# A change to a kernel

A Trainium2 kernel in raw Bass. Each change is traced through the code before it is run; then its result is given, and at the end why.

## The inputs

The reference program's inputs, by name, type and shape:

~~~text
x: float32 [50000, 256]
src: int32 [12500]
dst: int32 [12500]
edge_attr_256: float32 [12500, 256]
L0_gnn_W1: float32 [256, 512]
L0_gnn_b1: float32 [512]
L0_gnn_bn_gamma: float32 [512]
L0_gnn_bn_beta: float32 [512]
L0_gnn_W2: float32 [512, 256]
L0_gnn_b2: float32 [256]
L0_gnn_ln_w: float32 [256]
L0_gnn_ln_b: float32 [256]
L0_gnn_gn_w: float32 [256]
L0_gnn_gn_b: float32 [256]
L0_gnn_gn_ms: float32 [256]
L1_gnn_W: float32 [256, 256]
L1_gnn_M: float32 [256, 256]
~~~

## The kernel

This version passes the check below. Parts that the changes do not touch are left out, as marked.

~~~python
# ... lines 1 to 7 stand in the diff
ALU = mybir.AluOpType
ACT = mybir.ActivationFunctionType
NODES, CH, HID, EDGES = 50000, 256, 512, 12500
P = 128
T = 3
TILES = NODES // P
GROUPS = TILES // T
REST = NODES - P * TILES
NG = GROUPS + 1
GC = P * T
TW = 4
WHOLE = TILES // TW
NW = WHOLE + 2
GW = P * TW
UW, RU = 24, 8
KC = CH // P
HC = HID // P
EP = P - 1
ET = -(-EDGES // EP)
EREST = EDGES - EP * (ET - 1)
# ... lines 28 to 33 stand in the diff
    k, u, r, n = at
    return k - lag, (u - lag) % n, r + (u - lag) // n, n
def ring(at, size):
    k, u, r, n = at
    assert n % size == 0
    return u % size, r * (n // size) + u // size
def is_int(k):
    return isinstance(k, int)
def inside(at, n):
    return not is_int(at[0]) or 0 <= at[0] < n
def after(eng, sem, count):
    if not is_int(count) or count > 0:
        eng.wait_ge(sem, count)
# ... lines 47 to 57 left out
def wide_shape(k):
    if not is_int(k) or k < WHOLE:
        return P, TW
    return (P, TILES - WHOLE * TW) if k == WHOLE else (REST, 1)
# ... lines 62 to 64 left out
def wide_rows(table, k):
    if is_int(k) and k == NW - 1:
        return table[P * TILES:NODES, :].rearrange("(p t) c -> p t c", t=1)
    n = wide_shape(k)[1]
# ... lines 69 to 81 stand in the diff
        step((k, k % unroll, k // unroll, unroll))
GU, EU = 8, 6
EH = EU // 2
AHEAD = 12
def mixed_rounds(eng, group, edge, group_flush, edge_flush):
    def one_round(i):
        for u in range(GU):
            group(back((i * GU + u, u, i, GU), -AHEAD))
            if u % 4 < 3:
                e = u // 4 * 3 + u % 4
                edge((i * EU + e, e, i, EU))
    full = NG // GU
# ... lines 94 to 101 left out
    for j in range(max(len(left), len(tiles))):
        for kind, k in left[j:j + 1] + tiles[j:j + 1]:
            if kind == "g":
                group((k, k % GU, k // GU, GU))
            else:
# ... lines 107 to 113 stand in the diff
    sorted_src = nc.dram_tensor("sorted_src", (ST * P, 1), I32, kind="Internal").ap()
# ... lines 115 to 127 stand in the diff
            phase.append(nc.alloc_semaphore(name))
            return phase[-1]
# ... lines 130 to 133 left out
        bank = [ctx.enter_context(nc.psum_tensor(f"bank{i}", [P, 512], FP32)) for i in range(2)]
        pair = [ctx.enter_context(nc.psum_tensor(f"pair{i}", [P, 2, 512], FP32)) for i in range(3)]
        ident = sb("ident", [P, P])
# ... lines 137 to 145 left out
        Ws = sb("Ws", [P, KC, CH])
# ... lines 147 to 150 left out
        unsorted = sb("unsorted", [1, 1], I32)
        index = sb("index", [P, ET, 4], I32)
# ... lines 153 to 158 stand in the diff
        bnA = sb("bnA", [P, HC])
# ... lines 160 to 165 stand in the diff
        b2v, lnwv, lnbv, gnwv, gnbv, gnmsv = (vec[:, 12 + 2 * i:14 + 2 * i] for i in range(6))
        def dst_columns(t):
            return dst_table[bass.ds(t * P, P)].rearrange("(a n) -> a n", a=1).broadcast_to([P, P])
# ... lines 169 to 171 left out
        consts = sem("consts")
        pool_consts = sem("pool_consts")
        ident_zero = sem("ident_zero")
# ... lines 175 to 180 stand in the diff
        idx_chain = sem("idx_chain")
# ... lines 182 to 209 left out
        ea_in = [sem(f"ea_in{s}") for s in range(EU)]
# ... lines 211 to 217 stand in the diff
        evar_done = sem("evar_done")
# ... lines 219 to 236 left out
        GH = 4
        with ExitStack() as scope, nc.Block() as block:
            zeros = sb("zeros", [P, 512], scope=scope)
            vec_rows = sb("vec_rows", [24, P], scope=scope)
            dst_f = sb("dst_f", [P, ET], scope=scope)
            last_of = sb("last_of", [P, ET], scope=scope)
# ... lines 243 to 248 stand in the diff
            next_rows = sb("next_rows", [ET, P], I32, scope=scope)
            rows_f = sb("rows_f", [ET, 3, P], scope=scope)
            src_f = sb("src_f", [P, ET], scope=scope)
# ... lines 252 to 271 left out
            hr = sb("hr", [P, GH, T, CA], scope=scope)
# ... lines 273 to 276 left out
            e_d = sb("e_d", [P, EU, CH], scope=scope)
# ... lines 278 to 284 left out
            idx = sb("idx", [P, EU, 4], I32, scope=scope)
# ... lines 286 to 292 left out
            def _(sp):
# ... lines 294 to 301 left out
                def edge(at):
# ... lines 303 to 315 left out
                    if inside(at, ET):
# ... lines 317 to 319 left out
                        sp.dma_start(sum_table[bass.ds(t * P, P), :], e_tot[:, s, 0:CH]).then_inc(sum_out[s], 16)
                group((0, 0, 0, GU))
                sp.wait_ge(pads, 1)
                full = EP * (ET - 1)
                for tile, table, shift in ((src_rows, src, 0), (dst_rows, dst, 0), (next_rows, dst, 1)):
                    sp.dma_start(tile[0:ET - 1, 1:P],
# ... lines 326 to 334 stand in the diff
                unsorted_sp = sp.value_load(unsorted[0:1, 0:1], min_val=0, max_val=1)
# ... lines 336 to 348 left out
                sp.dma_start(W1s[:], W1.rearrange("(k p) n -> p k n", p=P)).then_inc(split_loaded, 16)
# ... lines 350 to 360 stand in the diff
                             ).then_inc(ids_in, 16)
                sp.dma_start(ids[0:REST, (NW - 1) * TW:(NW - 1) * TW + 1], id_table[P * TILES:NODES, :]).then_inc(ids_in, 16)
# ... lines 363 to 366 left out
            def _(pool):
# ... lines 368 to 381 left out
                def edge(at):
# ... lines 383 to 387 left out
                    pool.indirect_dma_start(e_s[:, s, :], None, x[:, :],
                                            bass.IndirectOffsetOnAxis(ap=idx[:, s, 0:1], axis=0),
                                            bounds_check=NODES - 1, oob_is_err=False).then_inc(sd_in[s], 16)
# ... lines 391 to 394 left out
                    pool.indirect_dma_start(e_d[:, s, :], None, x[:, :],
                                            bass.IndirectOffsetOnAxis(ap=idx[:, s, 1:2], axis=0),
                                            bounds_check=NODES - 1, oob_is_err=False).then_inc(sd_in[s], 16)
                    if is_int(t) and t == 0:
                        pool.wait_ge(ids_clear, 32)
                    pool.indirect_dma_start(id_table[:, :],
# ... lines 401 to 406 stand in the diff
                                   pattern=[[-1, P]], channel_multiplier=1).then_inc(ident_made, 1)
                pool.iota(edge_id[:], [[P, ET]], base=0, channel_multiplier=1).then_inc(pool_consts, 1)
                pool.wait_ge(flag_made, 1)
                with pool.If(pool.value_load(unsorted[0:1, 0:1], min_val=0, max_val=1) > 0):
                    pool.iota(order_i[:], [[1, CW]], base=0, channel_multiplier=0).then_inc(pool_consts, 1)
                    pool.memset(edge_pairs[:], NO_ROW).then_inc(pairs_clear, 1)
                    pool.wait_ge(pairs_clear, 1)
                    full = P * (ST - 1)
# ... lines 415 to 535 left out
            def _(dve):
# ... lines 537 to 571 left out
                def edge(at):
# ... lines 573 to 625 left out
                    if inside(six, ET):
# ... lines 627 to 630 left out
                        dve.scalar_tensor_tensor(out=e_q[:, s, 0:CH + 1], in0=e_tot[:, s, 0:CH + 1],
                                                 scalar=once_last[:, bass.ds(t, 1)], in1=e_hd[:, s, 0:CH + 1], op0=ALU.mult,
# ... lines 633 to 640 stand in the diff
                dve.memset(zeros[:], 0.0).then_inc(consts, 1)
# ... lines 642 to 647 left out
                dve.reduce_max(falls[:, P:P + 1], falls[:, 1:P], axis=mybir.AxisListType.X).then_inc(falls_made, 1)
                dve.wait_ge(falls_turned, 1)
                dve.reduce_max(any_fall[:], pair[1][0:1, 1, 0:ET], axis=mybir.AxisListType.X).then_inc(falls_made, 1)
# ... lines 651 to 708 left out
                dve.tensor_scalar(key_tmp[:], last_of[:], -float(NO_ROW), float(NO_ROW), ALU.mult,
                                  ALU.add).then_inc(idx_chain, 1)
                dve.wait_ge(idx_chain, 4)
                dve.tensor_tensor(key_tmp[:], key_tmp[:], dst_f[:], ALU.add).then_inc(idx_chain, 1)
                dve.wait_ge(idx_chain, 5)
                dve.tensor_copy(index[:, :, 2], key_tmp[:])
                dve.wait_ge(pool_consts, 1)
# ... lines 716 to 721 stand in the diff
                                         op0=ALU.mult, op1=ALU.mult).then_inc(index_made, 1)
# ... lines 723 to 737 left out
            def _(pe):
# ... lines 739 to 781 left out
                pe.transpose(pair[1][0:1, 1, 0:ET], falls[:, P:P + 1], ident[0:ET, 0:ET]).then_inc(falls_turned, 1)
                pe.wait_ge(falls_made, 3)
                pe.wait_ge(rows_float, 1)
                for j in range(3):
                    pe.transpose(pair[1][:, 0, j * P:j * P + ET], rows_f[:, j, :], ident[0:ET, 0:ET])
                pe.matmul(pair[1][:, 1, 0:ET], rows_f[:, 1, P - 1:P].broadcast_to([ET, P]), ident[0:ET, 0:ET],
                          start=True, stop=True).then_inc(turned, 1)
# ... lines 789 to 794 stand in the diff
# ... lines 795 to 800 left out
        N = float(NODES)
        bn_ready = sem("bn_ready")
# ... lines 803 to 808 stand in the diff
        y_stays = sb("y_stays", [P, KEPT, KC, GW], scope=kept)
        def stays(k):
            return is_int(k) and k < KEPT
        x2_in = [sem(f"x2_in{s}") for s in range(NU)]
# ... lines 813 to 821 stand in the diff
        t2_made = sem("t2_made")
# ... lines 823 to 830 left out
        yst_done = sem("yst_done")
        hT_ps, z_ps, y_ps = pair[0], [pair[1][:, 0, :], pair[1][:, 1, :], pair[2][:, 0, :], pair[2][:, 1, :]], bank
        with ExitStack() as scope, nc.Block() as block:
            xr = sb("xr2", [P, NU, TW, CH], scope=scope)
            ar = sb("ar2", [P, AU, TW, CH], scope=scope)
            hr = sb("hr2", [P, AU, TW, CH], scope=scope)
# ... lines 837 to 842 left out
# ... lines 843 to 850 stand in the diff
                return y_stays[:, k, :, :] if stays(k) else yr[:, s, :, :]
            @block.sync
            def _(sp):
                def step(at):
                    if inside(at, NW):
                        k = at[0]
                        s, used = ring(at, NU)
                        p, n = wide_shape(k)
                        if is_int(k) and k < KEPT + NU:
                            after(sp, h2n_done, k - NU + 1)
                        else:
                            after(sp, xh_out[s], 16 * (used - KEPT // NU))
                        sp.dma_start(xbuf(k, s)[0:p, 0:n, :], wide_rows(x, k)).then_inc(x2_in[s], 16)
                    three = back(at, 3)
                    if inside(three, NW) and not stays(three[0]):
                        k = three[0]
                        s, _ = ring(three, NU)
                        p, n = wide_shape(k)
                        sp.wait_ge(xh2_done, k + 1)
                        sp.dma_start(wide_rows(xh_table, k), xr[0:p, s, 0:n, :]).then_inc(xh_out[s], 16)
                    six = back(at, 6)
                    if inside(six, NW) and not stays(six[0]):
                        k = six[0]
                        s, _ = ring(six, AU)
                        n = wide_columns(k)
# ... lines 876 to 921 stand in the diff
# ... lines 922 to 972 left out
                def step(at):
                    keep_y(back(at, 2))
                    keep_high(back(at, -1))
                    pieces = norm(back(at, -2))
                    for m in range(HC):
                        hidden(at, m)
                        for piece in (pieces[0:2], pieces[2:4], [], [])[m]:
                            piece()
# ... lines 981 to 995 left out
            def _(dve):
# ... lines 997 to 1017 left out
                def stats(at, c):
# ... lines 1019 to 1025 left out
                    one = dve.bn_stats(yst[:, c, bass.ds(k, 1), :].rearrange("p a b -> p (a b)"),
# ... lines 1027 to 1032 stand in the diff
                    k = at[0]
# ... lines 1034 to 1038 left out
                def low(at, m):
# ... lines 1040 to 1045 left out
                    dve.tensor_tensor(rL[:, s, m, 0:n], r32[:, m, 0:n], rH[:, s, m, 0:n].bitcast(FP32),
                                      ALU.subtract).then_inc(rl_kept, 1)
                def step(at):
                    stats(back(at, 2), 0)
                    keep_low(back(at, -1))
                    stats(back(at, 2), 1)
                    high(at, 0)
                    low(at, 0)
                    high(at, 1)
                    low(at, 1)
                    add(back(at, -2))
                    high(at, 2)
# ... lines 1058 to 1063 stand in the diff
                    ins.then_inc(c0, 1)
                    dve.wait_ge(c0, count[0])
# ... lines 1066 to 1088 left out
                link(dve.reciprocal(small[:, 6, :], small[:, 4, :]))
                link(dve.tensor_tensor(bnA[:], small[:, 6, :], gammav, ALU.mult))
# ... lines 1091 to 1097 stand in the diff
                    if not inside(at, NW):
# ... lines 1099 to 1108 left out
                    last.then_inc(t2_made, 1)
# ... lines 1110 to 1138 left out
                def step(at):
                    first = is_int(at[0]) and at[0] == 0
                    if not first:
                        turn(back(at, -1))
                    for m in range(HC):
                        hidden(at, m)
                        if first and m == 1:
                            turn(back(at, -1))
                        output(back(at, 1), m)
# ... lines 1148 to 1168 left out
        mu_in = sem("mu_in")
# ... lines 1170 to 1178 left out
        row = [small[:, i, 0:2] for i in range(16)]
# ... lines 1180 to 1182 left out
        def skipped(s):
# ... lines 1184 to 1190 stand in the diff
        g_done = sem("g_done")
        gt_made = sem("gt_made")
        x1_done = sem("x1_done")
# ... lines 1194 to 1203 left out
        early_in = sem("early_in")
# ... lines 1205 to 1211 left out
        with ExitStack() as scope, nc.Block() as block:
# ... lines 1213 to 1215 left out
            x1r = sb("x1r", [P, RU, TW, CH], scope=scope)
# ... lines 1217 to 1219 left out
            slot = sb("slot", [P, UW // RU, RU * TW], I32, scope=scope)
# ... lines 1221 to 1230 left out
            def _(sp):
                def load(at):
# ... lines 1233 to 1238 left out
                    if not (is_int(k) and k < RL):
                        sp.wait_ge(x1_done, k - RL + 1)
                        sp.wait_ge(g_done, k - RL + 1)
# ... lines 1242 to 1254 stand in the diff
                    late = back(at, 8)
                    if inside(late, NW):
                        k = late[0]
                        s, _ = ring(late, OL)
                        p, n = wide_shape(k)
                        sp.wait_ge(o_done, k + 1)
                        sp.dma_start(wide_rows(out, k), orr[0:p, s, 0:n, :]).then_inc(o_out[s], 16)
                for k in range(KEPT, RL):
# ... lines 1263 to 1269 stand in the diff
            @block.gpsimd
            def _(pool):
                def set_slots(r, part):
                    first = r * UW + part * RU
                    if is_int(r) and first >= NW:
                        return
# ... lines 1276 to 1282 stand in the diff
                    if u in (3, 11):
                        set_slots(r, u // RU + 1)
                    if u == 19:
                        set_slots(r + 1, 0)
                    if not inside(at, NW):
                        return
                    s, _ = ring(at, RU)
                    part = u // RU
                    p, n = wide_shape(k)
                    pool.wait_ge(slot_set, 3 * r + 1 + part)
# ... lines 1293 to 1311 stand in the diff
                def step(at):
# ... lines 1313 to 1363 left out
            def _(dve):
                def step(at):
                    one = back(at, 1)
                    if inside(one, NW):
                        k = one[0]
                        s, used = ring(one, RL)
                        b, bused = ring(one, RU)
                        p, n = wide_shape(k)
                        if not stays(k):
# ... lines 1373 to 1379 stand in the diff
                        dve.tensor_tensor(flat(x1r[:, b, :, :], p, n), flat(xh, p, n),
                                          flat(pair[0][:, :, :], p, n), ALU.add).then_inc(x1_done, 1)
# ... lines 1382 to 1418 left out
                    if inside(seven, NW):
# ... lines 1420 to 1425 left out
                        dve.scalar_tensor_tensor(out=flat(orr[:, s, :, :], p, n), in0=flat(pair[2][:, :, :], p, n),
                                                 scalar=0.0, in1=flat(x1r[:, b, :, :], p, n),
                                                 op0=ALU.max, op1=ALU.add).then_inc(o_done, 1)
                count = [0]
                def link(ins):
                    count[0] += 1
# ... lines 1432 to 1441 stand in the diff
                link(dve.tensor_tensor(row[1], row[0], row[0], ALU.mult))
                dve.tensor_tensor(row[2], row[1], V, ALU.add).then_inc(vg_in, 1)
                dve.wait_ge(vg_made, 1)
                dve.tensor_copy(row[3], vg.broadcast_to([P, 2])).then_inc(v1_made, 1)
# ... lines 1446 to 1467 left out
            def _(pe):
                def step(at):
                    if inside(at, NW):
# ... lines 1471 to 1475 left out
                        for j in range(n):
                            for c in range(KC):
# ... lines 1478 to 1483 stand in the diff
                        s, _ = ring(five, 2)
                        p, n = wide_shape(k)
# ... lines 1486 to 1504 left out
                pe.wait_ge(mu_in, 1)
# ... lines 1506 to 1509 left out
                for c in range(KC):
# ... lines 1511 to 1516 stand in the diff
        XU = 28
# ... lines 1518 to 1520 left out
        s4_in = [sem(f"s4_in{s}") for s in range(XU)]
        d4_in = [sem(f"d4_in{s}") for s in range(XU)]
# ... lines 1523 to 1537 left out
        with ExitStack() as scope, nc.Block() as block:
# ... lines 1539 to 1562 left out
            def _(sp):
# ... lines 1564 to 1570 left out
                def step(at):
                    load_index(back(at, -2))
                    t = at[0]
                    s, _ = ring(at, XH)
                    after(sp, sel4_done, t - XH + 1)
                    sp.nop(nofuse=True)
                    sp.dma_start(e_bc[:, s, :], dst_columns(t)).then_inc(bc4_in[s], 16)
                    load_targets(back(at, -2))
                def load_targets(at):
# ... lines 1580 to 1582 left out
                    s, _ = ring(at, XU)
# ... lines 1584 to 1590 stand in the diff
                load_targets((1, 1, 0, XU))
                rounds(sp, step, ET - 2, XU, 2, 2)
            @block.gpsimd
            def _(pool):
                def step(at):
                    if inside(at, ET) and not is_early(at[0]):
                        t = at[0]
                        s, used = ring(at, XU)
                        after(pool, hn4_done, t - XU + 1)
# ... lines 1600 to 1607 stand in the diff
                        s, used = ring(late, XU)
                        if is_early(t):
                            pool.wait_ge(idx4_in[s], 16)
                        pool.wait_ge(o4_done, t + 1)
                        pool.nop(nofuse=True)
                        pool.indirect_dma_start(out[:, :], bass.IndirectOffsetOnAxis(ap=idx[:, s, 2:3], axis=0),
                                                e_o[:, s, :], None, bounds_check=NODES - 1,
                                                oob_is_err=False).then_inc(o4_out[s], 16)
# ... lines 1616 to 1715 left out
            def _(pe):
                def step(at):
# ... lines 1718 to 1734 left out
                    if inside(five, ET):
# ... lines 1736 to 1740 left out
                        parts = [(e_hT, Ws, c) for c in range(KC)] + [(e_sT, Ms, c) for c in range(KC)]
                        for i, (a, w, c) in enumerate(parts):
# ... lines 1743 to 1748 stand in the diff
# ... lines 1749 to 1764 left out
~~~

## The check

Each version is built for the chip and then run in the instruction-level simulator with its race detector on. The run must end, and the outputs must be finite and agree with the reference within bounds. A version can fail by a data race, a semaphore race, a deadlock, NaN or inf, wrong values, a read of memory that it has not written, or a refusal by the build. The simulator fills memory that was never written with NaN and refuses most reads of bytes that still belong to an earlier tile.

## Change 1, to the kernel above

~~~diff
--- before.py
+++ after.py
@@ -1,7 +1,6 @@
 import concourse.bass as bass
 from concourse import mybir
 from contextlib import ExitStack
-import math
 FP32 = mybir.dt.float32
 FP32R = mybir.dt.float32r
 I32 = mybir.dt.int32
@@ -28,6 +27,8 @@
 ST = -(-EDGES // P)
 SREST = EDGES - P * (ST - 1)
 NO_ROW = 1 << 20
+FREE = ET * P + NODES
+CLEAR, CLEARS = 100, 5
 EPS = 1e-5
 CA = CH + 16
 def back(at, lag):
@@ -69,13 +70,18 @@
     return table[0:P * TILES, :].rearrange("(p t) c -> p t c", t=TILES)[:, bass.ds(k * TW, n), :]
 def group_block(table, k):
     return table[k] if is_int(k) else table[bass.ds(k, 1)].rearrange("a p c n -> (a p) c n")
-def rounds(eng, step, steps, unroll, peel, flush):
+def rounds(eng, step, steps, unroll, peel, flush, middle=None):
     def one_round(i):
         for u in range(unroll):
             step((i * unroll + u, u, i, unroll))
     full = steps // unroll
     for i in range(peel):
         one_round(i)
+    if middle is not None:
+        with eng.Fori(peel, full // 2) as i:
+            one_round(i)
+        middle()
+        peel = full // 2
     with eng.Fori(peel, full) as i:
         one_round(i)
     for k in range(full * unroll, steps + flush):
@@ -107,7 +113,7 @@
                 edge((k, k % EU, k // EU, EU))
 def gnn_kernel(nc, x, src, dst, edge_attr, W1, b1, bn_gamma, bn_beta, W2, b2, ln_w, ln_b,
                gn_w, gn_b, gn_ms, W, M, out):
-    sum_table = nc.dram_tensor("sum_table", (ET * P, CH), FP32, kind="Internal").ap()
+    sum_table = nc.dram_tensor("sum_table", (ET * P + P, CH), FP32, kind="Internal").ap()
     index_table = nc.dram_tensor("index_table", (P, ET, 4), I32, kind="Internal").ap()
     id_table = nc.dram_tensor("id_table", (NODES, 1), I32, kind="Internal").ap()
     dst_table = nc.dram_tensor("dst_table", (ET * P,), I32, kind="Internal").ap()
@@ -115,13 +121,13 @@
     sorted_dst = nc.dram_tensor("sorted_dst", (ST * P, 1), I32, kind="Internal").ap()
     sorted_attr = nc.dram_tensor("sorted_attr", (ST * P, CH), FP32, kind="Internal").ap()
     xh_table = nc.dram_tensor("xh_table", (NODES, CH), FP32, kind="Internal").ap()
-    x1_table = nc.dram_tensor("x1_table", (NODES, CH), FP32, kind="Internal").ap()
-    x1d_table = nc.dram_tensor("x1d_table", (ET * P, CH), FP32, kind="Internal").ap()
+    x1_table = nc.dram_tensor("x1_table", (FREE, CH), FP32, kind="Internal").ap()
+    source_table = nc.dram_tensor("source_table", (NODES, 1), I32, kind="Internal").ap()
+    place_table = nc.dram_tensor("place_table", (NODES, 1), I32, kind="Internal").ap()
     yT_table = nc.dram_tensor("yT_table", (NW, P, KC, GW), FP32, kind="Internal").ap()
     with ExitStack() as ctx:
         def sb(name, shape, dt=FP32, scope=ctx, side="left"):
-            size = 4 * math.prod(shape[1:])
-            return scope.enter_context(nc.sbuf_tensor(name, shape, dt, side=side, align_bytes=512 if size >= 512 else 64))
+            return scope.enter_context(nc.sbuf_tensor(name, shape, dt, side=side, align_bytes=64))
         weights = ctx.enter_context(ExitStack())
         phase = []
         def sem(name):
@@ -153,6 +159,8 @@
         rstd = sb("rstd", [P, NG * T])
         nmr = sb("nmr", [P, NG * T])
         ids = sb("ids", [P, 4 * UW * TW + RU * TW], I32)
+        source_slot = sb("source_slot", [P, ET], I32)
+        places = sb("places", [P, 4 * UW * TW + RU * TW], I32)
         sums = sb("sums", [P, 4])
         mh = sb("mh", [P, 2])
         small = sb("small", [P, 16, 4])
@@ -160,6 +168,7 @@
         bnC = sb("bnC", [P, HC])
         yst = sb("yst", [P, KC, NW, 6])
         ymv = sb("ymv", [P, KC, 2])
+        y_parts = sb("y_parts", [P, KC, 2, 2])
         gnP = sb("gnP", [P, KC])
         gnQ = sb("gnQ", [P, KC])
         b1v, gammav, betav = vec[:, 0:4], vec[:, 4:8], vec[:, 8:12]
@@ -175,6 +184,8 @@
         ident_made = sem("ident_made")
         pads = sem("pads")
         ids_clear = sem("ids_clear")
+        blank_ids = sem("blank_ids")
+        blank_out = sem("blank_out")
         rows_float = sem("rows_float")
         ends_made = sem("ends_made")
         turned = sem("turned")
@@ -211,7 +222,6 @@
         id_out = [sem(f"id_out{s}") for s in range(EU)]
         sum_out = [sem(f"sum_out{s}") for s in range(EU)]
         got_index = sem("got_index")
-        index_out = sem("index_out")
         ids_set = sem("ids_set")
         ids_in = sem("ids_in")
         est_done = sem("est_done")
@@ -243,6 +253,7 @@
             once_last = sb("once_last", [P, ET], scope=scope)
             carry_key = sb("carry_key", [P, ET], scope=scope)
             edge_id = sb("edge_id", [P, ET], I32, scope=scope)
+            no_source = sb("no_source", [P, TILES], I32, scope=scope)
             no_rows = sb("no_rows", [P, TILES], I32, scope=scope)
             src_rows = sb("src_rows", [ET, P], I32, scope=scope)
             dst_rows = sb("dst_rows", [ET, P], I32, scope=scope)
@@ -326,9 +337,15 @@
                                  table[shift:shift + full].rearrange("(t p) -> t p", p=EP)).then_inc(idx_loaded, 16)
                     sp.dma_start(tile[ET - 1:ET, 1:1 + EREST - shift],
                                  table[full + shift:EDGES].rearrange("(a p) -> a p", a=1)).then_inc(idx_loaded, 16)
+                sp.wait_ge(blank_ids, 1)
                 sp.dma_start(id_table[0:P * TILES, :].rearrange("(p t) a -> p (t a)", t=TILES),
                              no_rows[:]).then_inc(ids_clear, 16)
                 sp.dma_start(id_table[P * TILES:NODES, :], no_rows[0:REST, 0:1]).then_inc(ids_clear, 16)
+                sp.wait_ge(consts, 1)
+                sp.dma_start(source_table[0:P * TILES, :].rearrange("(p t) a -> p (t a)", t=TILES),
+                             no_source[:]).then_inc(blank_out, 16)
+                sp.dma_start(source_table[P * TILES:NODES, :], no_source[0:REST, 0:1]).then_inc(blank_out, 16)
+                sp.dma_start(sum_table[ET * P:ET * P + P, :], zeros[:, 0:CH]).then_inc(blank_out, 16)
                 for k in range(1, 4):
                     group((k, k, 0, GU))
                 sp.wait_ge(flag_made, 1)
@@ -350,11 +367,10 @@
                 sp.dma_start(W2s[:], W2.rearrange("(k p) n -> p k n", p=P)).then_inc(split_loaded, 16)
                 sp.wait_ge(dst_out, 16)
                 sp.wait_ge(index_made, 1)
-                sp.dma_start(index_table[:, :, :], index[:]).then_inc(index_out, 16)
                 for k in range(GU, AHEAD):
                     group((k, k % GU, k // GU, GU))
                 mixed_rounds(sp, group, edge, 0, 8)
-                sp.wait_ge(index_out, 16)
+                sp.wait_ge(blank_out, 48)
                 sp.wait_ge(ids_clear, 32)
                 sp.wait_ge(ids_set, 1)
                 sp.dma_start(ids[:, 0:TILES], id_table[0:P * TILES, :].rearrange("(p t) a -> p (t a)", t=TILES)
@@ -401,6 +417,7 @@
                                             bass.IndirectOffsetOnAxis(ap=idx[:, s, 2:3], axis=0),
                                             idx[:, s, 3:4], None,
                                             bounds_check=NODES - 1, oob_is_err=False).then_inc(id_out[s], 16)
+                pool.iota(no_rows[:], [[0, TILES]], base=ET * P, channel_multiplier=1).then_inc(blank_ids, 1)
                 pool.memset(ident[:], 0.0).then_inc(ident_zero, 1)
                 pool.wait_ge(ident_zero, 1)
                 pool.affine_select(out=ident[:], in_=ident[:], compare_op=ALU.not_equal, fill=1.0, base=0,
@@ -633,8 +650,8 @@
                                                  op1=ALU.add).then_inc(q_done, 1)
                 dve.memset(src_rows[:], 0)
                 dve.memset(dst_rows[:], NO_ROW)
-                dve.memset(next_rows[:], NO_ROW + 1)
-                dve.memset(no_rows[:], NO_ROW).then_inc(pads, 1)
+                dve.memset(next_rows[:], NO_ROW + 1).then_inc(pads, 1)
+                dve.memset(no_source[:], FREE)
                 dve.memset(ones[:], 1.0)
                 dve.memset(mean_of[:], 1.0 / CH)
                 dve.memset(eps[:], EPS)
@@ -716,6 +733,7 @@
                 dve.tensor_copy(index[:, :, 3], edge_id[:])
                 dve.tensor_scalar(real_edge[:], dst_f[:], float(NODES), 2.0, ALU.is_lt, ALU.mult).then_inc(idx_chain, 1)
                 dve.wait_ge(idx_chain, 6)
+                dve.tensor_scalar(source_slot[:], src_f[:], float(ET * P), None, ALU.add)
                 dve.memset(er_factor[:, :, 0], 1.0)
                 dve.tensor_tensor(er_factor[:, :, 1], last_of[:], real_edge[:], ALU.mult)
                 dve.scalar_tensor_tensor(out=once_last[:], in0=last_of[:], scalar=0.5, in1=real_edge[:],
@@ -789,6 +807,9 @@
                 for k in range(AHEAD):
                     group((k, k % GU, k // GU, GU))
                 mixed_rounds(pe, group, edge, 3, 7)
+        def turn_over(pe, target, times):
+            for _ in range(times):
+                pe.matmul(target, ident[:], Ws[:].rearrange("p a b -> p (a b)"), start=True, stop=True)
         next_phase()
         c0 = sem("c0")
         d_copied = sem("d_copied")
@@ -803,6 +824,7 @@
         NU = 4
         AU = 2
         KEPT = 2 * NU
+        MOST = NW - 7
         NPEEL = KEPT // NU + 2
         kept = ctx.enter_context(ExitStack())
         xh_kept = sb("xh_kept", [P, KEPT, TW, CH], scope=kept)
@@ -813,9 +835,14 @@
         a2_in = [sem(f"a2_in{s}") for s in range(AU)]
         y_out = [sem(f"y_out{s}") for s in range(AU)]
         xh_out = [sem(f"xh_out{s}") for s in range(NU)]
-        blank_made = sem("blank_made")
         slots_clear = sem("slots_clear")
-        a2_clear = sem("a2_clear")
+        sources_out = sem("sources_out")
+        places_in = sem("places_in")
+        places_set = sem("places_set")
+        places_joined = sem("places_joined")
+        places_out = sem("places_out")
+        looked_up = sem("looked_up")
+        index_out = sem("index_out")
         h2n_done = sem("h2n_done")
         xh2_done = sem("xh2_done")
         h2_done = sem("h2_done")
@@ -843,8 +870,7 @@
             rH = sb("rH", [P, 2, HC, GW], FP32R, scope=scope)
             rL = sb("rL", [P, 2, HC, GW], FP32R, scope=scope)
             yr = sb("yr", [P, AU, KC, GW], scope=scope)
-            blank = sb("blank", [P, CH], scope=scope)
-            idx = sb("idx2", [P, AU, TW], I32, scope=scope)
+            targets = sb("targets", [P, 4 * UW * TW + RU * TW], I32, scope=scope)
             def xbuf(k, s):
                 return xh_kept[:, k, :, :] if stays(k) else xr[:, s, :, :]
             def ybuf(k, s):
@@ -876,46 +902,97 @@
                         sp.wait_ge(y_kept, k + 1)
                         sp.dma_start(group_block(yT_table, k)[:, :, 0:n], yr[:, s, :, 0:n]).then_inc(y_out[s], 16)
                     if inside(at, ET):
-                        if is_int(at[0]) and at[0] == 0:
-                            sp.wait_ge(blank_made, 1)
-                        sp.dma_start(x1d_table[bass.ds(at[0] * P, P), :], blank[:]).then_inc(slots_clear, 16)
+                        sp.dma_start(x1_table[bass.ds(at[0] * P, P), :], sum_table[ET * P:ET * P + P, :]).then_inc(slots_clear, 16)
+                        clear(at[0])
+                def clear(i):
+                    first = i * CLEAR * CLEARS + ET * P
+                    sp.dma_start(x1_table[bass.ds(first, CLEAR * CLEARS), :].rearrange("(a p) c -> a p c", a=CLEARS),
+                                 sum_table[ET * P:ET * P + CLEAR, :].rearrange("(a p) c -> a p c", a=1).broadcast_to(
+                                     [CLEARS, CLEAR, CH])).then_inc(slots_clear, 16)
+                for i in range(ET, NODES // (CLEAR * CLEARS)):
+                    clear(i)
                 rounds(sp, step, WHOLE - 2, NU, NPEEL, NW - WHOLE + 2 + 6)
-                sp.wait_ge(slots_clear, 16 * ET)
+                sp.wait_ge(slots_clear, 16 * (ET + NODES // (CLEAR * CLEARS)))
                 for s in range(AU):
                     sp.wait_ge(y_out[s], 16 * (-(-(NW - s) // AU) - KEPT // AU))
                 for s in range(NU):
                     sp.wait_ge(xh_out[s], 16 * (-(-(NW - s) // NU) - KEPT // NU))
             @block.gpsimd
             def _(pool):
-                def step(at):
-                    if inside(at, NW):
-                        k = at[0]
-                        s, _ = ring(at, AU)
-                        p, n = wide_shape(k)
-                        after(pool, t2_made, k - AU + 1)
+                def gather(k):
+                    s = k % AU
+                    p, n = wide_shape(k)
+                    after(pool, t2_made, k - AU + 1)
+                    pool.nop(nofuse=True)
+                    for j in range(n):
+                        c = k * TW + j
+                        pool.indirect_dma_start(ar[0:p, s, j, :], None, sum_table[:, :],
+                                                bass.IndirectOffsetOnAxis(ap=ids[0:p, c:c + 1], axis=0),
+                                                bounds_check=ET * P + P - 1, oob_is_err=False
+                                                ).then_inc(a2_in[s], 16)
+                def residual(k):
+                    s, h = k % NU, k % AU
+                    p, n = wide_shape(k)
+                    pool.wait_ge(h2n_done, k + 1)
+                    pool.nop(nofuse=True)
+                    pool.tensor_tensor(xbuf(k, s)[0:p, 0:n, :], xbuf(k, s)[0:p, 0:n, :], hr[0:p, h, 0:n, :],
+                                       ALU.add).then_inc(xh2_done, 1)
+                def place_source(t):
+                    after(pool, sources_out, 16 * t)
+                    pool.nop(nofuse=True)
+                    pool.indirect_dma_start(source_table[:, :],
+                                            bass.IndirectOffsetOnAxis(ap=index[:, t, 0:1], axis=0),
+                                            source_slot[:, t:t + 1], None, bounds_check=NODES - 1,
+                                            oob_is_err=False).then_inc(sources_out, 16)
+                def load_places():
+                    pool.wait_ge(sources_out, 16 * ET)
+                    pool.wait_ge(places_set, 1)
+                    pool.nop(nofuse=True)
+                    pool.dma_start(places[:, 0:TILES], source_table[0:P * TILES, :].rearrange(
+                        "(p t) a -> p (t a)", t=TILES)).then_inc(places_in, 16)
+                    pool.dma_start(places[0:REST, (NW - 1) * TW:(NW - 1) * TW + 1],
+                                   source_table[P * TILES:NODES, :]).then_inc(places_in, 16)
+                def store_places():
+                    pool.wait_ge(places_joined, 3)
+                    pool.nop(nofuse=True)
+                    pool.dma_start(place_table[0:P * TILES, :].rearrange("(p t) a -> p (t a)", t=TILES),
+                                   places[:, 0:TILES]).then_inc(places_out, 16)
+                    pool.dma_start(place_table[P * TILES:NODES, :],
+                                   places[0:REST, (NW - 1) * TW:(NW - 1) * TW + 1]).then_inc(places_out, 16)
+                def look_up(t):
+                    if t == 0:
+                        pool.wait_ge(places_out, 32)
                         pool.nop(nofuse=True)
-                        pool.memset(ar[0:p, s, 0:n, :], 0.0)
-                        pool.tensor_copy(idx[0:p, s, 0:n], ids[0:p, bass.ds(k * TW, n)]).then_inc(a2_clear, 1)
-                        pool.wait_ge(a2_clear, k + 1)
+                    pool.indirect_dma_start(index[:, t, 1:2], None, place_table[:, :],
+                                            bass.IndirectOffsetOnAxis(ap=index[:, t, 0:1], axis=0),
+                                            bounds_check=NODES - 1, oob_is_err=False).then_inc(looked_up, 16)
+                def sources(k, half):
+                    if 2 <= k < 48:
+                        first = (2 * (k - 2) + half) * ET // 92
+                        for t in range(first, (2 * (k - 2) + half + 1) * ET // 92):
+                            place_source(t)
+                    if k == 49 and half == 0:
+                        load_places()
+                    if k == 54 and half == 1:
+                        store_places()
+                    if 55 <= k < 96:
+                        first = (2 * (k - 55) + half) * ET // 82
+                        for t in range(first, (2 * (k - 55) + half + 1) * ET // 82):
+                            look_up(t)
+                    if k == 97 and half == 0:
+                        pool.wait_ge(looked_up, 16 * ET)
                         pool.nop(nofuse=True)
-                        if is_int(k) and k == 1:
-                            pool.memset(blank[:], 0.0).then_inc(blank_made, 1)
-                        for j in range(n):
-                            pool.indirect_dma_start(ar[0:p, s, j, :], None, sum_table[:, :],
-                                                    bass.IndirectOffsetOnAxis(ap=idx[0:p, s, j:j + 1], axis=0),
-                                                    bounds_check=ET * P - 1, oob_is_err=False
-                                                    ).then_inc(a2_in[s], 16)
-                    two = back(at, 2)
-                    if inside(two, NW):
-                        k = two[0]
-                        s, _ = ring(two, NU)
-                        h, _ = ring(two, AU)
-                        p, n = wide_shape(k)
-                        pool.wait_ge(h2n_done, k + 1)
-                        pool.nop(nofuse=True)
-                        pool.tensor_tensor(xbuf(k, s)[0:p, 0:n, :], xbuf(k, s)[0:p, 0:n, :], hr[0:p, h, 0:n, :],
-                                           ALU.add).then_inc(xh2_done, 1)
-                rounds(pool, step, WHOLE - 2, NU, NPEEL, NW - WHOLE + 2 + 2)
+                        pool.dma_start(index_table[:, :, :], index[:]).then_inc(index_out, 16)
+                for k in range(NW + 2):
+                    if k < NW:
+                        gather(k)
+                    if k == 1:
+                        pool.memset(places[:], NO_ROW).then_inc(places_set, 1)
+                    sources(k, 0)
+                    if k >= 2:
+                        residual(k - 2)
+                    sources(k, 1)
+                pool.wait_ge(index_out, 16)
             @block.scalar
             def _(act):
                 def norm(at):
@@ -1027,6 +1104,19 @@
                                        ybuf(k, s)[:, c, 0:n])
                     if c == KC - 1:
                         one.then_inc(yst_done, 1)
+                def join_places():
+                    dve.wait_ge(places_in, 32)
+                    dve.tensor_scalar(targets[:], ids[:], float(ET * P), float(FREE), ALU.is_ge,
+                                      ALU.mult).then_inc(places_joined, 1)
+                    dve.wait_ge(places_joined, 1)
+                    dve.tensor_tensor(targets[:], targets[:], ids[:], ALU.add).then_inc(places_joined, 1)
+                    dve.wait_ge(places_joined, 2)
+                    dve.tensor_tensor(places[:], places[:], targets[:], ALU.min).then_inc(places_joined, 1)
+                def most(at):
+                    if is_int(at[0]) and at[0] in (MOST + 3, MOST + 5):
+                        c = (at[0] - MOST - 3) // 2
+                        dve.wait_ge(yst_done, MOST)
+                        dve.bn_aggr(y_parts[:, c, 0, :], yst[:, c, 0:MOST, :].rearrange("p a b -> p (a b)"))
                 def high(at, m):
                     if not inside(at, NW):
                         return
@@ -1058,6 +1148,7 @@
                     low(at, 2)
                     high(at, 3)
                     low(at, 3)
+                    most(at)
                 count = [0]
                 def link(ins):
                     count[0] += 1
@@ -1091,7 +1182,7 @@
                 link(dve.tensor_tensor(small[:, 7, :], bnA[:], small[:, 5, :], ALU.mult))
                 dve.tensor_tensor(bnC[:], small[:, 7, :], betav, ALU.add).then_inc(bn_ready, 1)
                 add((1, 1, 0, NU))
-                rounds(dve, step, WHOLE - 2, NU, NPEEL, NW - WHOLE + 2 + 2)
+                rounds(dve, step, WHOLE - 2, NU, NPEEL, NW - WHOLE + 2 + 2, join_places)
             @block.tensor
             def _(pe):
                 def turn(at):
@@ -1184,7 +1275,6 @@
             return 1 if s < KEPT else 0
         xh_in = [sem(f"xh_in{s}") for s in range(RL)]
         y_in = [sem(f"y_in{s}") for s in range(RL)]
-        x1_out = [sem(f"x1_out{s}") for s in range(RU)]
         o_out = [sem(f"o_out{s}") for s in range(OL)]
         xd_out = [sem(f"xd_out{s}") for s in range(RU)]
         slot_set = sem("slot_set")
@@ -1242,13 +1332,6 @@
                     sp.dma_start(xh_slot(s)[0:p, 0:n, :], wide_rows(xh_table, k)).then_inc(xh_in[s], 16)
                     sp.dma_start(y_slot(s)[:, :, 0:c], group_block(yT_table, k)[:, :, 0:c]).then_inc(y_in[s], 16)
                 def step(at):
-                    two = back(at, 2)
-                    if inside(two, NW):
-                        k = two[0]
-                        s, _ = ring(two, RU)
-                        p, n = wide_shape(k)
-                        sp.wait_ge(x1_done, k + 1)
-                        sp.dma_start(wide_rows(x1_table, k), x1r[0:p, s, 0:n, :]).then_inc(x1_out[s], 16)
                     ahead = back(at, -LEAD)
                     if not is_int(ahead[0]) or ahead[0] >= RL:
                         load(ahead)
@@ -1263,7 +1346,6 @@
                     load((k, k, 0, UW))
                 rounds(sp, step, WHOLE - LEAD, UW, 1, LEAD + NW - WHOLE + 9)
                 for s in range(RU):
-                    sp.wait_ge(x1_out[s], 16 * (-(-(NW - s) // RU)))
                     sp.wait_ge(xd_out[s], 16 * sum(wide_shape(k)[1] for k in range(s, NW, RU)))
                 for s in range(OL):
                     sp.wait_ge(o_out[s], 16 * (-(-(NW - s) // OL)))
@@ -1276,7 +1358,7 @@
                     for s in range(RU):
                         after(pool, xd_out[s], 16 * TW * (3 * r - 2 + part))
                     pool.nop(nofuse=True)
-                    pool.tensor_copy(slot[:, part, :], ids[:, bass.ds(first * TW, RU * TW)]
+                    pool.tensor_copy(slot[:, part, :], places[:, bass.ds(first * TW, RU * TW)]
                                      ).then_inc(slot_set, 1)
                 def step(at):
                     k, u, r, _ = at
@@ -1293,19 +1375,19 @@
                     pool.wait_ge(x1_done, k + 1)
                     pool.nop(nofuse=True)
                     for j in range(n):
-                        pool.indirect_dma_start(x1d_table[:, :],
+                        pool.indirect_dma_start(x1_table[:, :],
                                                 bass.IndirectOffsetOnAxis(ap=slot[0:p, part, s * TW + j:s * TW + j + 1], axis=0),
-                                                x1r[0:p, s, j, :], None, bounds_check=ET * P - 1,
+                                                x1r[0:p, s, j, :], None, bounds_check=FREE - 1,
                                                 oob_is_err=False).then_inc(xd_out[s], 16)
                 set_slots(0, 0)
                 rounds(pool, step, NW, UW, 1, 0)
                 for s in range(RU):
-                    pool.wait_ge(x1_out[s], 16 * (-(-(NW - s) // RU)))
+                    pool.wait_ge(xd_out[s], 16 * sum(wide_shape(k)[1] for k in range(s, NW, RU)))
                 pool.nop(nofuse=True)
                 for t in range(EARLY):
                     pool.indirect_dma_start(early_rows(t), None, x1_table[:, :],
-                                            bass.IndirectOffsetOnAxis(ap=index[:, t, 0:1], axis=0),
-                                            bounds_check=NODES - 1, oob_is_err=False).then_inc(early_in, 16)
+                                            bass.IndirectOffsetOnAxis(ap=index[:, t, 1:2], axis=0),
+                                            bounds_check=FREE - 1, oob_is_err=False).then_inc(early_in, 16)
                 pool.wait_ge(early_in, 16 * EARLY)
             @block.scalar
             def _(act):
@@ -1373,7 +1455,6 @@
                             dve.wait_ge(xh_in[s], 16 * (used + 1 - skipped(s)))
                         xh = xh_slot(s)
                         dve.wait_ge(gt_made, k + 1)
-                        after(dve, x1_out[b], 16 * bused)
                         after(dve, xd_out[b], 16 * TW * bused)
                         after(dve, h1_done, k - RU + 1)
                         after(dve, o_done, k - RU + 1)
@@ -1432,10 +1513,20 @@
                     ins.then_inc(c1, 1)
                     dve.wait_ge(c1, count[0])
                 for c in range(KC):
-                    last = dve.bn_aggr(ymv[:, c, :], yst[:, c, :, :].rearrange("p a b -> p (a b)"))
-                last.then_inc(mu_in, 1)
+                    last = dve.bn_aggr(y_parts[:, c, 1, :], yst[:, c, MOST:NW, :].rearrange("p a b -> p (a b)"))
+                E, V = ymv[:, :, 0], ymv[:, :, 1]
+                early = MOST * GW / NODES
+                link(last)
+                link(dve.tensor_tensor(row[13], y_parts[:, :, 0, 0], y_parts[:, :, 1, 0], ALU.subtract))
+                dve.scalar_tensor_tensor(out=E, in0=row[13], scalar=early, in1=y_parts[:, :, 1, 0],
+                                         op0=ALU.mult, op1=ALU.add).then_inc(mu_in, 1)
+                dve.scalar_tensor_tensor(out=row[13], in0=row[13], scalar=early * (1 - early), in1=row[13],
+                                         op0=ALU.mult, op1=ALU.mult)
+                link(dve.tensor_scalar(row[14], y_parts[:, :, 0, 1], early, None, ALU.mult))
+                link(dve.scalar_tensor_tensor(out=row[14], in0=y_parts[:, :, 1, 1], scalar=1 - early, in1=row[14],
+                                              op0=ALU.mult, op1=ALU.add))
+                link(dve.tensor_tensor(V, row[14], row[13], ALU.add))
                 dve.wait_ge(mu_in, 1)
-                E, V = ymv[:, :, 0], ymv[:, :, 1]
                 dve.wait_ge(mu_made, 1)
                 link(dve.tensor_copy(row[15], mu.broadcast_to([P, 2])))
                 link(dve.tensor_tensor(row[0], E, row[15], ALU.subtract))
@@ -1478,6 +1569,8 @@
                                 last = pe.transpose(tile_of(pair[0], j)[0:p, c * P:(c + 1) * P],
                                                     gr[:, s, c, j * P:j * P + p], ident[:])
                         last.then_inc(gt_made, 1)
+                        if is_int(k) and k < 6:
+                            turn_over(pe, bank[0][:, :], 1)
                     five = back(at, 5)
                     if inside(five, NW):
                         k = five[0]
@@ -1511,6 +1604,7 @@
                     last = pe.matmul(vg, mean_of[:], row[2][:, c:c + 1], start=c == 0, stop=c == KC - 1)
                 last.then_inc(vg_made, 1)
                 pe.wait_ge(v1_made, 1)
+                turn_over(pe, bank[0][:, :], 4)
                 rounds(pe, step, NW, UW, 1, 6)
         kept.close()
         next_phase()
@@ -1584,7 +1678,7 @@
                     after(sp, hn4_done, t - XU + 1)
                     after(sp, o4_done, t - XU + 1)
                     sp.nop(nofuse=True)
-                    sp.dma_start(e_d[:, s, :], x1d_table[bass.ds(t * P, P), :]).then_inc(d4_in[s], 16)
+                    sp.dma_start(e_d[:, s, :], x1_table[bass.ds(t * P, P), :]).then_inc(d4_in[s], 16)
                 load_index((0, 0, 0, XU))
                 load_index((1, 1, 0, XU))
                 load_targets((0, 0, 0, XU))
@@ -1600,8 +1694,8 @@
                         pool.wait_ge(idx4_in[s], 16 * (used + 1))
                         pool.nop(nofuse=True)
                         pool.indirect_dma_start(source_rows(s), None, x1_table[:, :],
-                                                bass.IndirectOffsetOnAxis(ap=idx[:, s, 0:1], axis=0),
-                                                bounds_check=NODES - 1, oob_is_err=False).then_inc(s4_in[s], 16)
+                                                bass.IndirectOffsetOnAxis(ap=idx[:, s, 1:2], axis=0),
+                                                bounds_check=FREE - 1, oob_is_err=False).then_inc(s4_in[s], 16)
                     late = back(at, LATE)
                     if inside(late, ET):
                         t = late[0]
@@ -1743,6 +1837,7 @@
                             last = pe.matmul(u_ps[ring(five, 2)[0]], a[:, s, c, :], w[:, c, :],
                                              start=i == 0, stop=i == len(parts) - 1)
                         last.then_inc(u4_made, 1)
+                turn_over(pe, pair[2][:, 0, :], 6)
                 rounds(pe, step, ET, XU, 2, 5)
 _INS = ['x', 'src', 'dst', 'edge_attr_256', 'L0_gnn_W1', 'L0_gnn_b1', 'L0_gnn_bn_gamma', 'L0_gnn_bn_beta',
         'L0_gnn_W2', 'L0_gnn_b2', 'L0_gnn_ln_w', 'L0_gnn_ln_b', 'L0_gnn_gn_w', 'L0_gnn_gn_b', 'L0_gnn_gn_ms',
~~~

### Trace

**Step 1. Hunks in order.**
- `math` is dropped. `FREE`, `CLEAR, CLEARS` are added, and `rounds` gains `middle`.
- DRAM: `sum_table` gains P rows, `x1_table` has FREE rows, `source_table` and `place_table` are new, `x1d_table` is gone.
- `sb` alignment becomes 64. New SBUF: `source_slot`, `places`, `y_parts`, `no_source`, `targets`. `blank` and `idx2` are gone.
- Semaphores: `blank_ids`, `blank_out`, `sources_out`, `places_*`, `looked_up` are new. `index_out` moves to phase 2. `blank_made`, `a2_clear`, `x1_out` are gone.
- Phase 1: `no_rows` comes from iota, two blank tables are written, and `source_slot` is computed.
- Phase 2: sync clears `x1_table`. The pool is unrolled, with `place_source`, `load_places`, `store_places` and `look_up`. Vector gets `join_places` and `most`.
- Phase 3: scatter by `places`, statistics in two parts, `turn_over` into `bank[0]`.
- Phase 4: gathers use column 1, targets are read from `x1_table`, and `turn_over` writes `pair[2]`.

**Step 2. Constants.** TILES = 390, WHOLE = 97, NW = 99. ET = ceil(12500/127) = 99. FREE = 12672 + 50000 = 62672.

**Step 3. Phase 1 blanks.** `no_rows` is written by the pool, `.then_inc(blank_ids, 1)`, and sync has `sp.wait_ge(blank_ids, 1)`. `no_source` and `zeros` are written on Vector. Is `no_source` covered by `consts`? Its memset precedes `dve.memset(zeros[:], 0.0).then_inc(consts, 1)` on the same engine, and sync waits on `consts`. Three DMAs give 48, and `sp.wait_ge(blank_out, 48)` matches.

**Step 4. Clearing `x1_table`.** Steps run to k = 104, so all at[0] of 0..98 occur: 99 blocks of 128 rows cover 0..12671. `clear(i)` for 0..98 inside the steps plus `clear(99)` outside covers 12672..62671, ending exactly at FREE. The DMAs number 99 + 100 = 199, equal to `ET + NODES // (CLEAR * CLEARS)`. The broadcast repeats a source only.

**Step 5. Place arithmetic.** A target node has ids < 12672, so the min keeps its slot. A node that is only a source gets 12672 + src, against targets of at least 75344. A node that is neither gets 62672, above `FREE - 1`, and is dropped. All values stay far below 2^24, so fp32 arithmetic is exact. Repeated sources inside one scatter write the same value.

**Step 6. Pool schedule counts.** `place_source` runs for k = 2..47, halves 0..91, reaching 92*99//92 = 99. `look_up` runs for k = 55..95, halves 0..81, reaching 99. `load_places()` runs at k = 49, half 0, after `gather(49)`. `store_places()` runs at k = 54.

**Step 7. Where does Vector sit when it asks for `places_in`?** `rounds(dve, step, WHOLE - 2, NU, NPEEL, ..., join_places)` has steps = 95, unroll = 4, peel = 8//4 + 2 = 4. Thus `full` = 23 and `full // 2` = 11. The peeled rounds cover k = 0..15, and the first loop covers i = 4..10, so k = 16..43. Then comes `middle()`, whose first line is `dve.wait_ge(places_in, 32)`. Vector is strict FIFO, so step 44 cannot start before that wait is met.

Work issued by then: `add((1, 1, 0, NU))` before the rounds, then `add(back(at, -2))` in steps 0..43, covering 2..45. The last add is 45. `high` and `low` have run through tile 43.

**Step 8. Can the pool reach its two loads?** `places_in` is raised only by `load_places()` at pool k = 49. In the loop, `gather(k)` stands before `sources(k, 0)`, and it holds `after(pool, t2_made, k - AU + 1)` with AU = 2.
- gather(47) needs `t2_made` ≥ 46.
- gather(48) needs 47.
- gather(49) needs 48.

So the pool needs tiles 0..47 counted in `t2_made`.

**Step 9. Who raises `t2_made`?** A first reading puts it in Vector's `add`. That is wrong: the line follows the `@block.tensor` header and `def turn(at):`, so it belongs to TensorE's `turn`. TensorE's step k issues `turn(back(at, -1))`, that is tile k+1, then `hidden(at, m)` and `output(back(at, 1), m)`. Tile 47 is turned in TensorE step 46.

Two routes show that step 46 is out of reach:
- `turn` frees `ar` for the next gather, so it should consume what `add` made. Add 45 is Vector's last, so turn(45) is the last and `t2_made` stops at 46. Then gather(48) already blocks. The wait inside `turn` is left out.
- Even if turn(46) were free, TensorE step 45 contains `output(44, m)`, which should need `rH` and `rL` of tile 44. Vector makes those through `high` and `low` in its step 44, behind the blocked wait. `t2_made` then stops at 47, and gather(49) needs 48.

The waits inside `output` are also left out. However, a correct kernel must order TensorE's reads of these rings after Vector's writes, and both routes stop the pool before `load_places`.

**Step 10. Does slack elsewhere open the cycle?** Pool tile 45 supplies add(45), and the pool may run on to 47 or 48 with its source scatters. `place_source` needs only `sources_out`, so all 99 finish at k = 47. `places_set` comes at k = 1. Only the gather wait stands in front of the load. No other engine raises `places_in`. The loop: Vector waits for the pool's k = 49 load, the pool waits for tile 47's turn, and TensorE waits for Vector's steps 44 and 45.

**Step 11. Remaining places.** `most` at steps 95 and 97 waits for `yst_done` ≥ 92, and at step 95 the stats of tile 93 are already issued. The merge uses early = 92*512/50000 = 0.94208, with the mean difference squared times early*(1-early), which is the right pooled variance. The links order the reads of `row[13]` and `row[14]` after their writes. The removed `x1_out` waits are replaced by `xd_out` for the same buffers. For `turn_over` into `bank[0]`, the other users in phase 3 are left out, so nothing is concluded.

**Step 12. Weighing.** The cycle in phase 2 is independent of timing and comes before any phase 3 or 4 doubt. The merge, the places and the clearing hold on the printed lines. The forecast is a deadlock: Vector halted on `places_in` after k = 43, the pool on `t2_made` at gather(48) or gather(49).

Verdict before the run: it deadlocks (chance of passing: 6 in 100).

### Result

The version deadlocked.

~~~text
DeadlockException: Deadlock detected!
simulate(): machine quiescent with 8 timeline(s) still parked — deadlock:
  Core 0: PE waits for DVE, DVE waits for PL, PL waits for PE.
  The program has branches, so an instruction said to be still to come may never run.
  Core 0: PE is stuck at I-10316 (EventSemaphore, just before kernel.py:1198): h2_done (Sem131) is 46 and must be >= 47. DVE I-9561 (TensorTensor, kernel.py:1082) would add 1, but comes 23 instructions after I-9497, where DVE is stuck; 8 more instructions would add to it.
  Core 0: DVE is stuck at I-9497 (TensorScalarPtr, kernel.py:1109): places_in (Sem123) is 0 and must be >= 32. PL I-6682 (DMACopy, kernel.py:951) would add 16, but comes 21 instructions after I-6649, where PL is stuck; 1 more instruction would add to it.
  Core 0: PL is stuck at I-6649 (EventSemaphore, just before kernel.py:929): t2_made (Sem132) is 46 and must be >= 47. PE I-10242 (Matmult, kernel.py:1198) adds 1 on each pass of its loop, and PE is stuck in that loop at I-10316; 9 more instructions would add to it.
  Core 0: ACT is stuck at I-8375 (RegisterAlu, just before kernel.py:1048): t2_made (Sem132) is 46 and must be >= 47. PE I-10242 (Matmult, kernel.py:1198) adds 1 on each pass of its loop, and PE is stuck in that loop at I-10316; 9 more instructions would add to it.
  Core 0: SP is stuck at I-24170 (FusedRegOps, just before kernel.py:896): xh2_done (Sem130) is 46 and must be >= 47. PL I-6664 (TensorTensor, kernel.py:938) w
~~~

## Trying a fix

Steps 7 to 9 found it, and the first route of step 9 is the one that bound: DVE holds at `places_in` 0 of 32, PE at `h2_done` 46 of 47, and PL at `t2_made` 46 of 47, which is gather(48).

~~~diff
--- before.py
+++ after.py
@@ -79,8 +79,9 @@
         one_round(i)
     if middle is not None:
-        with eng.Fori(peel, full // 2) as i:
+        half = -(-full // 2)
+        with eng.Fori(peel, half) as i:
             one_round(i)
         middle()
-        peel = full // 2
+        peel = half
     with eng.Fori(peel, full) as i:
         one_round(i)
~~~

`half` becomes 12, so `join_places` follows Vector step 47 and adds reach tile 49. gather(49) needs only `t2_made` 48, hence add 47 from step 45, and the load then follows without waiting for Vector. The join ends before `store_places` at k = 54 needs it. Only this call passes `middle`, and no space or count changes. The remaining risk is a later fault, perhaps in phase 3 or 4, that the deadlock hid. Chance of passing: 79 in 100.

The patched version passed the check.

The run confirms the cure; the patched version was not run on a chip. The join comes four steps later, no other order is added, and no part of the change is given up. "Only this call passes `middle`" holds for printed calls and guesses at left-out ones. "The join ends before `store_places` at k = 54 needs it" is not a matter of timing: the pool waits there for `places_joined` 3. The split at `half` stays untied to k = 49.

## Why change 1 failed

The rule comes from the code and the message: a blocking wait must not stand before work that its own increment depends on. Before the change `rounds` ran its loop without a `middle`, and Vector had no wait between two steps for anything loaded late in the pool's own sequence.

A chip would hang as well: the waits form a cycle whatever the timing, and the Trainium skill's page "Debugging Trainium Hangs" lists an unsatisfiable set of semaphore waits as a cause.

The trace in hindsight. The forecast was right. Step 9's first route decided it, together with step 7's count. Both routes in step 9 rested on left-out waits in `turn` and `output`. The message confirms the first; the second was not reached. Step 12 left "gather(48) or gather(49)" open; it is 48.

Step 10 is false in "the pool waits for tile 47's turn": at `gather(48)` it waits for the turn of tile 46. Its "TensorE waits for Vector's steps 44 and 45" is false too: it waits for add 46, in step 44. So is "Only the gather wait stands in front of the load": `residual(k - 2)` at k = 48 also stands before it, with `pool.wait_ge(h2n_done, k + 1)` for tile 46.

The run of the patched version found no fault in the other places of step 11, `turn_over` into `bank[0]` included.

To carry over. When a blocking wait is inserted part-way through one engine's software-pipelined loop, compute the last item that engine has supplied there, and compare it with the item that the producer of the awaited semaphore must pass first, ring depths and lags included.
